# A change to a kernel

A Trainium2 kernel in Tile for eight cores. Each change is traced through the code before it is run; then its result is given, and at the end why.

## The inputs

From the reference program:

~~~python
kernel_name = 'mk_decoder_postln_d1_seqx_r4_c0ace6'
~~~

The reference program's inputs, by name, type and shape, before any split over the cores:

~~~text
x: bfloat16 [4, 512, 256]
ctx_512: bfloat16 [4, 1024, 128]
L0_attn_Wq: bfloat16 [256, 1024]
L0_attn_Wk: bfloat16 [256, 1024]
L0_attn_Wv: bfloat16 [256, 1024]
L0_attn_Wo: bfloat16 [1024, 256]
L0_attn_bo: bfloat16 [256]
L0_xattn_Wk: bfloat16 [256, 256]
L0_xattn_bk: bfloat16 [256]
L0_xattn_Wq: bfloat16 [256, 256]
L0_xattn_bq: bfloat16 [256]
L0_xattn_Wv: bfloat16 [256, 256]
L0_xattn_bv: bfloat16 [256]
L0_xattn_Wck: bfloat16 [128, 256]
L0_xattn_bck: bfloat16 [256]
L0_xattn_Wcq: bfloat16 [256, 256]
L0_xattn_bcq: bfloat16 [256]
L0_xattn_Wcv: bfloat16 [128, 256]
L0_xattn_bcv: bfloat16 [256]
L0_xattn_Wp: bfloat16 [256, 256]
L0_xattn_bp: bfloat16 [256]
L0_ffn_w1: bfloat16 [1024, 256]
L0_ffn_conv_w: bfloat16 [1024, 1, 3]
L0_ffn_conv_b: bfloat16 [1024]
L0_ffn_w2: bfloat16 [256, 1024]
~~~

## The kernel

This version passes the check below. Parts that the changes do not touch are left out, as marked.

~~~python
# ... lines 1 to 3 stand in the diff
import concourse.tile as tile
from concourse import mybir
from concourse.libnrt import (
    PhysicalAddress,
    get_dma_mask_from_physical,
    logical_to_physical_core_id,
)
BF = mybir.dt.bfloat16
F16 = mybir.dt.float16
F32 = mybir.dt.float32
ALU = mybir.AluOpType
ACTF = mybir.ActivationFunctionType
AX = mybir.AxisListType
PE, DVE, POOL, SP, ACT = (
    mybir.EngineType.PE,
    mybir.EngineType.DVE,
    mybir.EngineType.Pool,
    mybir.EngineType.SP,
    mybir.EngineType.Activation,
)
NARM = 512
MAGIC = 1536.0
def input_shard_spec():
    return {}
def _peer(arm, dst_rank):
    base = arm.logical - arm.logical % 8
    phys = logical_to_physical_core_id(base + dst_rank, arm.node_id_4)
# ... lines 31 to 36 stand in the diff
    e0[0, :] = 1.0
    hm = np.zeros((128, 8), np.float32)
    for h in range(8):
        hm[16 * h : 16 * h + 16, h] = 1.0
    masks = np.zeros((2, 128, 2, 64), np.float32)
    i = np.arange(64)[:, None]
    c = np.arange(64)[None, :]
    for p in range(2):
        masks[p, :64, 0] = i <= c
        masks[p, 64:, 0] = i <= c + p - 1
        masks[p, :64, 1] = i <= c - p
        masks[p, 64:, 1] = i <= c
    bf = ml_dtypes.bfloat16
    return np.concatenate([ident, e0, hm], 1).astype(bf), masks.reshape(2, 128, 128).astype(bf)
def kernel(tc, ins, outs):
    nc = tc.nc
    out = outs[0]
    G = [list(range(8))]
# ... lines 55 to 70 stand in the diff
        b_ac, p_ac = pid_ac // 2, pid_ac % 2
        def load_xk(a, s):
            eng, b_, p_ = ((nc.sync, b_sp, p_sp), (nc.scalar, b_ac, p_ac))[s]
            src = xv[bass.ds(b_, 1), bass.ds(p_ if s == 0 else 1 - p_, 1), a]
            eng.dma_start(out=xk[a][64 * s : 64 * s + 64], in_=src.squeeze(0).squeeze(0))
        cst = t_([128, 264], BF, "cst")
        nc.scalar.dma_start(out=cst[:], in_=ctab[:, :])
        def wload(eng, pid, name, key):
            w = t_([128, 2, 512], BF, name)
            eng.dma_start(
                out=w[:],
                in_=ins[key][:, :].rearrange("(k p) n -> p k n", p=128)[:, :, bass.ds((pid % 2) * 512, 512)],
# ... lines 83 to 92 left out
        nc.gpsimd.dma_start(
            out=msk[:].rearrange("p a b -> p (a b)"), in_=mtab[bass.ds(pid_pl % 2, 1)].squeeze(0)
        )
        wo = t_([128, 4, 256], BF, "wo")
        nc.sync.dma_start(
            out=wo[:],
            in_=ins["L0_attn_Wo"][:, :].rearrange("(c k p) n -> c p k n", c=2, p=128)[bass.ds(p_sp, 1)].squeeze(0),
        )
        ctx_sb = t_([128, 8, 128], BF, "ctx_sb")
        nc.sync.dma_start(
            out=ctx_sb[:],
            in_=ins["ctx_512"][:, :, :].rearrange("b (k p) d -> b p k d", p=128)[bass.ds(b_sp, 1)].squeeze(0),
        )
        xo = t_([128, 2, 256], BF, "xo")
        nc.gpsimd.dma_start(
            out=xo[:],
            in_=ins["x"][:, :, :]
            .rearrange("b (t i two) d -> b two i t d", two=2, i=128)[bass.ds(pid_pl // 2, 1), bass.ds(pid_pl % 2, 1)]
            .squeeze(0)
            .squeeze(0),
        )
        bob = t_([128, 256], BF, "bob")
        nc.gpsimd.dma_start(out=bob[:], in_=ins["L0_attn_bo"][:].partition_broadcast(128))
        bias = t_([128, 6, 2], BF, "bias")
        for i, nm in enumerate(["bcq", "bq", "bck", "bk", "bv", "bcv"]):
            nc.gpsimd.dma_start(out=bias[:, i, :], in_=ins[f"L0_xattn_{nm}"][:].rearrange("(g p) -> p g", p=128))
        bpb = t_([128, 256], BF, "bpb")
        nc.gpsimd.dma_start(out=bpb[:], in_=ins["L0_xattn_bp"][:].partition_broadcast(128))
        wck = t_([128, 256], BF, "wck")
        nc.sync.dma_start(out=wck[:], in_=ins["L0_xattn_Wck"][:, :])
        wcv = t_([128, 256], BF, "wcv")
        nc.sync.dma_start(out=wcv[:], in_=ins["L0_xattn_Wcv"][:, :])
        def wload2(eng, name, key):
            w = t_([128, 2, 256], BF, name)
            eng.dma_start(out=w[:], in_=ins[key][:, :].rearrange("(k p) n -> p k n", p=128))
            return w
        wcq = wload2(nc.sync, "wcq", "L0_xattn_Wcq")
        wq2 = wload2(nc.sync, "wq2", "L0_xattn_Wq")
        wk2 = wload2(nc.sync, "wk2", "L0_xattn_Wk")
        wv2 = wload2(nc.sync, "wv2", "L0_xattn_Wv")
        wp = wload2(nc.sync, "wp", "L0_xattn_Wp")
        w1b = t_([128, 256], BF, "w1b")
        nc.sync.dma_start(out=w1b[:], in_=ins["L0_ffn_w1"][bass.ds(pid_sp * 128, 128), :])
        w2b = t_([128, 2, 128], BF, "w2b")
        nc.sync.dma_start(
            out=w2b[:],
            in_=ins["L0_ffn_w2"][:, :].rearrange("(o p) h -> p o h", p=128)[:, :, bass.ds(pid_sp * 128, 128)],
        )
        cwb = t_([128, 3], BF, "cwb")
        nc.sync.dma_start(
            out=cwb[:], in_=ins["L0_ffn_conv_w"][:, :, :].rearrange("h a t -> h (a t)")[bass.ds(pid_sp * 128, 128), :]
        )
        rcv1 = [t_([128, 256], BF, f"rcv1_{t}") for t in range(2)]
        x1Tp = [t_([128, 2, 128], BF, f"x1Tp{t}") for t in range(2)]
        W = t_([128, 257, 2], BF, "W")
        wall = t_([128, 8, 1024], BF, "wall")
        wsr = t_([128, 8, 2], F32, "wsr")
# ... lines 150 to 155 stand in the diff
            nc.vector.memset(PD[i][:, :, 0:64], 0.0)
        V = [t_([128, 8, 65], BF, f"V{k}") for k in range(4)]
        for k in range(4):
            nc.vector.memset(V[k][:, :, 64:65], 1.0)
        for t in range(2):
            nc.vector.memset(Gt[t][:], 0.0)
        nc.vector.memset(W[:], 0.0)
        mhalf = t_([128, 2], F32, "mhalf")
        nc.gpsimd.memset(mhalf[:], -0.5)
        Vc = [t_([128, 2, 16, 17], BF, f"Vc{k}") for k in range(4)]
# ... lines 166 to 170 left out
        ones32 = t_([128, 128], F32, "ones32")
        nc.gpsimd.memset(ones32[:], 1.0)
        cbp = t_([128, 1024], BF, "cbp")
        nc.gpsimd.memset(cbp[:], 0.0)
        nc.gpsimd.dma_start(out=cbp[0:1, :], in_=ins["L0_ffn_conv_b"][None, :])
        ident = cst[:, 0:128]
        e0 = cst[:, 128:256]
        hm = cst[:, 256:264]
        hmB = t_([128, 8, 128], BF, "hmB")
        nc.gpsimd.tensor_copy(out=hmB[:], in_=hm.rearrange("p (h o) -> p h o", o=1).to_broadcast([128, 8, 128]))
        ident16 = t_([128, 128], F16, "ident16")
        nc.gpsimd.tensor_copy(out=ident16[:], in_=ident)
        cnt = {"F": 0, "D": 0}
        def nextP(kind):
            cnt[kind] += 1
            bufs = PF if kind == "F" else PD
            return bufs[cnt[kind] % len(bufs)]
# ... lines 188 to 195 stand in the diff
            s_rcv1 = cc.sems[0:2]
            s_x1 = cc.sems[2:4]
# ... lines 198 to 203 stand in the diff
                    pnc, rid, mask = _peer(arm, r ^ 1)
                    for o, i, sem in parts_fn(r):
                        cc.remote_dma(o, i, remote_sem=sem, pid=pnc, routing_id=rid, dma_engine_mask=mask)
            def psS(name="S"):
                return ps.tile([128, 2, 512], F32, name=name, tag="S")
            def psO(shape, name="O"):
                return ps.tile(shape, F32, name=name, tag="O", bufs=2)
            def psT(shape, dt, name="T"):
                return ps.tile(shape, dt, name=name, tag="T", bufs=2)
            def vcopy(o, i):
# ... lines 214 to 216 left out
            def warm(n):
                st = psT([128, 512], F32, "warm")
                for i in range(n):
                    nc.tensor.matmul(st[:], wz[:, 0:128], wz[:], start=True, stop=True)
            bgq = []
            def bg(n):
                for g in list(bgq):
# ... lines 224 to 230 left out
                    n -= 1 if cost is None else cost
# ... lines 232 to 238 left out
            def drain_until(key):
                while key not in done:
# ... lines 241 to 247 left out
            def step(score, kind, scale, pvs, n_bg, mask=None):
                st = psS()
                score(st)
                if kind == "F":
                    P = nextP("F")
                    nc.scalar.activation(
                        out=P[:].rearrange("p a b -> p (a b)"),
                        in_=st[:].rearrange("p a b -> p (a b)"),
                        func=ACTF.Exp,
                        scale=scale,
                    )
                else:
                    P = nextP("D")
                    nc.scalar.activation(
                        out=P[:, :, 64:128],
                        in_=st[:].rearrange("p a (h c) -> p (a h) c", h=8),
                        func=ACTF.Exp,
                        scale=scale,
# ... lines 266 to 271 left out
                if mask is not None:
                    def apply(P):
                        if kind == "F":
                            v = P[:, :, 0:64]
                            m = mask.rearrange("p (o c) -> p o c", o=1).to_broadcast([128, 8, 64])
                        else:
                            v = P[:, :, 64:128].rearrange("p (a s h) c -> p a s h c", a=2, s=2)
                            m = mask
                        if kind == "F":
                            nc.vector.tensor_tensor(out=v, in0=v, in1=m, op=ALU.mult)
                        else:
                            for a in range(2):
                                nc.vector.tensor_tensor(out=v[:, a], in0=v[:, a], in1=m, op=ALU.mult)
                    pend.append((now[0] + 1, apply, P))
                    lag += 1
                pend.extend([(now[0] + lag, f, P) for f in pvs])
                now[0] += 1
                return P
            def flush(upto=1 << 30):
                todo = [e for e in pend if e[0] <= upto]
                pend[:] = [e for e in pend if e[0] > upto]
                for _, f, P in sorted(todo, key=lambda e: e[0]):
                    f(P)
# ... lines 295 to 297 left out
            def make_xT(a):
                tp = psT([128, 2, 256], BF)
                for k in range(2):
                    for kt in range(2):
                        nc.tensor.transpose(
                            tp[:, kt, k * 128 : k * 128 + 128], xk[a][:, k, kt * 128 : kt * 128 + 128], ident
                        )
                vcopy(xT[a][:], tp[:])
            def proj_bank(a, w, dst, bank, ce, st):
                for j in range(2):
                    hp = 2 * bank + j
                    for kt in range(2):
                        nc.tensor.matmul(
                            st[:, j], w[:, kt, hp * 128 : hp * 128 + 128], xT[a][:, kt], start=kt == 0, stop=kt == 1
                        )
                ce(dst[:, 2 * bank : 2 * bank + 2], st[:])
            def qflat(a):
                return QT[a][:].rearrange("p h k s i -> p h (k s i)")
            def projv(kb, ce):
                a, k = kb // 2, kb % 2
                st = psT([128, 512], F32, "projv")
                for kt in range(2):
                    nc.tensor.matmul(
                        st[:], xT[a][:, kt, k * 128 : k * 128 + 128], wv[:, kt], start=kt == 0, stop=kt == 1
                    )
                ce(V[kb][:, :, 0:64], st[:].rearrange("p (h d) -> p h d", h=8))
            Rall = t_([128, 96], F32, "Rall")
            def mask4(m, n):
                return m.rearrange("p (s o) c -> p s o c", o=1).to_broadcast([128, n, 4, 64])
            def l1_score(s, kb, t):
                def score(st):
                    for hp in range(4):
                        for h in range(2):
                            nc.tensor.matmul(
                                st[:, h, hp * 128 : hp * 128 + 128],
                                KT[kb // 2][64 * h : 64 * h + 64, hp, (kb % 2) * 128 : (kb % 2) * 128 + 128],
                                QT[t][64 * h : 64 * h + 64, hp, :, s, :],
                                start=hp == 0,
                                stop=hp == 3,
                            )
                return score
            def l1_diag_score(t):
                def score(st):
                    for hp in range(4):
                        for h in range(2):
                            nc.tensor.matmul(
                                st[:, h].rearrange("p (s x c) -> p s x c", s=2, x=4)[:, :, hp, :],
# ... lines 345 to 351 left out
            def l1_pv(P, key, kb, s, first, last):
                if first:
                    Oc[key] = [psO([128, 4, 65]) for _ in range(2)]
                O = Oc[key]
# ... lines 356 to 364 left out
            def l1_norm(key):
                s, t = key
                O = Oc[key]
# ... lines 368 to 387 left out
            def ln_stats(z, name):
                st6 = work.tile([128, 6], F32, name=f"st{name}")
                mv = work.tile([128, 2], F32, name=f"mv{name}")
                rs = work.tile([128, 1], F32, name=f"rs{name}")
                nc.vector.bn_stats(out=st6[:], in_=z)
                nc.vector.bn_aggr(out=mv[:], in_=st6[:])
                nc.vector.tensor_scalar(out=mv[:, 1:2], in0=mv[:, 1:2], scalar1=1e-5, scalar2=None, op0=ALU.add)
                nc.gpsimd.tensor_tensor(out=rs[:], in0=mv[:, 1:2], in1=mhalf[:, 0:1], op=ALU.pow)
                return mv, rs
            def ln_apply(o, z, mv, rs):
                nc.vector.tensor_scalar(
                    out=o, in0=z, scalar1=mv[:, 0:1], scalar2=rs[:], op0=ALU.subtract, op1=ALU.mult
                )
            def transpose2(src):
                tp = psT([128, 2, 128], BF)
# ... lines 403 to 405 left out
            def g_qproj(wt, bi, t, qz):
                st = psT([128, 2, 128], F32, "q")
# ... lines 408 to 426 left out
            def g_l1(key, On):
                s, t = key
                yield from later(2)
                tp = psT([128, 4, 128], BF)
# ... lines 431 to 436 left out
                acc = psT([128, 256], F32, "acc")
                for hp in range(4):
                    nc.tensor.matmul(acc[:], OT[:, hp], wo[:, hp], start=hp == 0, stop=hp == 3)
                if s == 1:
# ... lines 441 to 443 left out
                    cc.wait_inc(s_rcv1[t], 16, acquire=[rcv1[t][:]])
# ... lines 445 to 447 left out
                mv, rs = ln_stats(zz[t][:], "1")
# ... lines 449 to 454 left out
                tp = transpose2(x1b)
                vcopy(x1To[t][:], tp[:])
                send(lambda r: [(x1Tp[t][:], x1To[t][:], s_x1[t])])
                cc.wait_inc(s_x1[t], 16, acquire=[x1Tp[t][:]])
# ... lines 459 to 469 left out
            def ctx_half(i, ce=vcopy):
                tp = psT([128, 512], BF)
# ... lines 472 to 474 left out
            def ctx_k(g, i, act=False):
                st = psT([128, 512], F32, "kc")
# ... lines 477 to 483 left out
            def ctx_v(k2, ce=vcopy):
                st = psT([128, 2, 256], F32, "vc")
                for i in range(2):
                    kb = 2 * k2 + i
# ... lines 488 to 509 left out
            bpv = t_([128, 256], F32, "bpv")
# ... lines 511 to 516 left out
            def g_bpv():
                st = psT([128, 256], F32, "bpv")
# ... lines 519 to 577 left out
            def l2_norm(O, t, base, first):
# ... lines 579 to 582 left out
                dst = yc if first else ys
# ... lines 584 to 586 left out
            def out_proj(src, lag):
                tp = transpose2(src[:].rearrange("p h d -> p (h d)"))
# ... lines 589 to 592 left out
                acc = psT([128, 256], F32, "accp")
# ... lines 594 to 596 left out
            def g_cross_out(t):
                yield from later(3)
                acc = yield from out_proj(yc[t], 1)
# ... lines 600 to 607 left out
            def l2_pv(P, key, vmat, h0, n, first, last):
                if first:
                    Oc[key] = psO([128, 16, 17])
                O = Oc[key]
# ... lines 612 to 629 left out
            def g_kv2(t):
# ... lines 631 to 640 left out
                for g in range(2):
                    st = psT([128, 256], F32, "k2")
# ... lines 643 to 650 left out
                for i in range(2):
                    st = psT([128, 256], F32, "v2")
# ... lines 653 to 683 left out
            wmean = t_([128, 2], F32, "wmean")
# ... lines 685 to 689 left out
            def g_wsum():
# ... lines 691 to 694 left out
                inc = cc.remote_dma_broadcast_einops(wsr[:], wsum[:], remote_sem=s_ws, repeat="R p f -> S p R f")
                cc.wait_inc(s_ws, inc, acquire=[wsr[:]])
                yield
            def g_ffn_weights():
                tot = psT([128, 16], F32, "tot")
# ... lines 700 to 720 left out
                for i in range(2):
                    nc.vector.scalar_tensor_tensor(
# ... lines 723 to 727 left out
                        op1=ALU.subtract,
                    )
                yield
                for j in range(3):
                    nc.vector.tensor_scalar(
                        out=wtap[:, j], in0=wqi[0][:], scalar1=cwb[:, j : j + 1], scalar2=None, op0=ALU.mult
                    )
                yield
                yield from later(2)
                tp = psT([128, 8, 128], BF)
                for kt in range(2):
                    for j in range(3):
                        nc.tensor.transpose(tp[:, kt * 3 + j], wtap[:, j, kt * 128 : kt * 128 + 128], ident)
                for dt_ in range(2):
                    nc.tensor.transpose(tp[:, 6 + dt_], wqi[1][:, dt_ * 128 : dt_ * 128 + 128], ident)
                vcopy(wmine[:], tp[:].rearrange("p a b -> p (a b)"))
                inc = cc.remote_dma_broadcast_einops(wall[:], wmine[:], remote_sem=s_wall, repeat="R p f -> S p R f")
                cc.wait_inc(s_wall, inc, acquire=[wall[:]])
# ... lines 746 to 748 left out
            def g_l2_out(t, lag):
                acc = yield from out_proj(ys[t], lag)
                z = work.tile([128, 256], F32, name="z2")
                nc.vector.tensor_tensor(out=z[:], in0=acc[:], in1=x1p[t][:], op=ALU.add)
                mv, rs = ln_stats(z[:], "2")
                zc = work.tile([128, 256], F32, name="zc")
                nc.vector.tensor_scalar(out=zc[:], in0=z[:], scalar1=mv[:, 0:1], scalar2=None, op0=ALU.subtract)
                am = work.tile([128, 5], F32, name="am")
                nc.gpsimd.tensor_scalar(
                    out=am[:, 1:2], in0=rs[:], scalar1=mv[:, 1:2], scalar2=1e-5, op0=ALU.mult, op1=ALU.mult
                )
                nc.vector.tensor_reduce(
                    out=am[:, 0:1], in_=zc[:], axis=AX.X, op=ALU.max, apply_absolute_value=True
                )
                yield
                yield from later(3 * lag)
                nc.vector.tensor_scalar(
                    out=am[:, 2:3], in0=am[:, 0:1], scalar1=am[:, 1:2], scalar2=1.0 / 127, op0=ALU.max, op1=ALU.mult
                )
                nc.vector.reciprocal(out=am[:, 3:4], in_=am[:, 2:3])
                nc.vector.tensor_scalar(
                    out=am[:, 4:5],
                    in0=am[:, 2:3],
                    scalar1=rs[:],
                    scalar2=wmean[:, 0:1],
                    op0=ALU.mult,
                    op1=ALU.mult,
                )
                xr = work.tile([128, 256], F16, name="xr")
                xq = work.tile([128, 256], BF, name="xq")
                nc.vector.tensor_scalar(
                    out=xr[:], in0=zc[:], scalar1=am[:, 3:4], scalar2=MAGIC, op0=ALU.mult, op1=ALU.add
                )
                nc.vector.tensor_scalar(
                    out=xq[:], in0=xr[:], scalar1=MAGIC, scalar2=am[:, 4:5], op0=ALU.subtract, op1=ALU.mult
                )
                yield
                yield from later(2 * lag)
                tp = transpose2(xq)
                vcopy(xqT[t][:], tp[:].rearrange("p k c -> p c k"))
                def wparts(r):
                    o = (1 if r % 2 else 0) + 128 * t
                    return [(W[:, o : o + 128, :], xqT[t][:], s_w[t])]
                send(wparts)
                cc.wait_inc(s_w[t], 16, acquire=[W[:]])
                yield
                nc.vector.tensor_scalar(out=x2[t][:], in0=zc[:], scalar1=rs[:], scalar2=None, op0=ALU.mult)
# ... lines 796 to 799 left out
            for kb in range(8):
                for g in range(2):
                    cross_step(0, kb, g, 2)
                    if (kb, g) == (3, 1):
                        bgq.append(g_qproj(wq2, 1, 0, qzs[0]))
# ... lines 805 to 811 left out
            for kb in range(8):
                for g in range(2):
                    cross_step(1, kb, g, 1)
                    if (kb, g) == (1, 0):
                        drain_until(("c", 0))
                        bgq.append(g_l2_out(0, 1))
                    if (kb, g) == (4, 0):
                        bgq.append(g_qproj(wq2, 1, 1, qzs[1]))
# ... lines 820 to 824 left out
            for kb in range(2):
                for g in range(2):
                    self_step(1, kb, g, 1, False, kb == 1 and g == 1)
# ... lines 828 to 830 left out
            def ffn_mm(t, hh, j):
                c0 = t * 128
                for kt in range(2):
                    lhs = (W[:, c0 : c0 + 128, kt], xqT[t][:, :, kt], W[:, c0 + 1 : c0 + 129, kt])[j]
                    rhs = wall[:, hh * 4 : hh * 4 + 4, (kt * 3 + j) * 128 : (kt * 3 + j) * 128 + 128]
                    nc.tensor.matmul(stf[t, hh], lhs, rhs, start=False, stop=(kt == 1 and j == 2))
            def ffn_bias(t, hh):
                nc.tensor.matmul(stf[t, hh], e0, cbp[:, hh * 512 : hh * 512 + 512], start=True, stop=False)
# ... lines 839 to 842 left out
            sb = [psS("ffn") for _ in range(2)]
# ... lines 844 to 848 left out
            for hh in range(2):
                stf[1, hh] = psO([128, 512], "ffn")[:]
                ffn_bias(1, hh)
            for _ in range(2):
                next(lo)
            for hh in range(2):
                ffn_mm(1, hh, 1)
            for hh in range(2):
                ffn_mm(0, hh, 2)
            for hh in range(2):
                ffn_mm(1, hh, 0)
# ... lines 860 to 865 stand in the diff
                hx[t] = t_([128, 4], F32, f"hx{t}")
                for hh in range(2):
                    th[t, hh] = t_([128, 512], F32, f"th{t}{hh}")
                    h2[t, hh] = t_([128, 512], F32, f"h2{t}{hh}")
                    hr[t, hh] = t_([128, 512], F16, f"hr{t}{hh}")
                    hq[t, hh] = t_([128, 4, 128], BF, f"hq{t}{hh}")
            def f_tanh(t, hh):
                nc.scalar.activation(out=th[t, hh][:], in_=stf[t, hh], func=ACTF.Tanh, scale=0.5)
            def f_h2(t, hh):
                nc.vector.scalar_tensor_tensor(
                    out=h2[t, hh][:], in0=th[t, hh][:], scalar=1.0, in1=stf[t, hh], op0=ALU.add, op1=ALU.mult
                )
            def f_max(t, hh):
                nc.vector.tensor_reduce(
                    out=hm2[t][:, hh : hh + 1], in_=h2[t, hh][:], axis=AX.X, op=ALU.max, apply_absolute_value=True
# ... lines 881 to 883 left out
            def f_scale2(t):
                nc.vector.tensor_scalar(
                    out=hx[t][:, 1:2], in0=hx[t][:, 0:1], scalar1=2e-5, scalar2=1.0 / 127, op0=ALU.max, op1=ALU.mult
                )
            def f_scale3(t):
                nc.vector.reciprocal(out=hx[t][:, 2:3], in_=hx[t][:, 1:2])
            def f_scale4(t):
                nc.vector.tensor_scalar(
                    out=hx[t][:, 3:4],
                    in0=hx[t][:, 1:2],
                    scalar1=wmean[:, 1:2],
                    scalar2=0.5,
                    op0=ALU.mult,
                    op1=ALU.mult,
                )
            def f_round(t, hh, act):
                if act:
                    nc.scalar.activation(
                        out=hr[t, hh][:], in_=h2[t, hh][:], func=ACTF.Identity, bias=magic[:], scale=hx[t][:, 2:3]
                    )
                else:
                    nc.vector.tensor_scalar(
                        out=hr[t, hh][:], in0=h2[t, hh][:], scalar1=hx[t][:, 2:3], scalar2=MAGIC, op0=ALU.mult, op1=ALU.add
                    )
            fo = [sb[t][:, 1, 0:256] for t in range(2)]
            def f_quant(t, hh, act):
                tp = psT([128, 4, 128], F16, "ht")
                for ho in range(4):
                    nc.tensor.transpose(tp[:, ho], hr[t, hh][:, ho * 128 : ho * 128 + 128], ident16[:])
                if act:
                    nc.scalar.activation(out=hq[t, hh][:], in_=tp[:], func=ACTF.Copy, bias=-MAGIC)
                else:
                    nc.vector.tensor_scalar(out=hq[t, hh][:], in0=tp[:], scalar1=-MAGIC, scalar2=None, op0=ALU.add)
            def f_w2(t, hh):
                for ho in range(4):
                    nc.tensor.matmul(
                        fo[t],
                        hq[t, hh][:, ho],
                        wall[:, hh * 4 + ho, 768:1024],
# ... lines 923 to 925 left out
            def ffn_out(t):
                z3 = work.tile([128, 256], F32, name="z3")
                nc.vector.scalar_tensor_tensor(
                    out=z3[:], in0=fo[t], scalar=hx[t][:, 3:4], in1=x2[t][:], op0=ALU.mult, op1=ALU.add
                )
                mv, rs = ln_stats(z3[:], "3")
                ob = Gt[t][:, 0, :]
                ln_apply(ob, z3[:], mv, rs)
                for arm in tc.SwitchCoreId([POOL], n=NARM):
                    r = arm.logical % 8
                    if r:
                        pnc, rid, mask = _peer(arm, 0)
                        cc.remote_dma(
# ... lines 939 to 950 stand in the diff
                nc.scalar.dma_start(out=ov[t, :, 2:4], in_=gv[:, 2:4])
            warm(7)
            for t in range(2):
                for hh in range(2):
                    f_tanh(t, hh)
            f_h2(0, 0)
            f_max(0, 0)
# ... lines 958 to 963 stand in the diff
            f_max(1, 0)
            f_scale3(0)
            f_round(0, 0, True)
            f_round(0, 1, True)
            f_h2(1, 1)
            f_scale4(0)
            f_max(1, 1)
            f_quant(0, 0, True)
            f_scale1(1)
            f_scale2(1)
            f_scale3(1)
            f_round(1, 0, False)
            f_round(1, 1, False)
            f_scale4(1)
            f_quant(0, 1, True)
            f_w2(0, 0)
            f_quant(1, 0, True)
            f_w2(0, 1)
# ... lines 982 to 986 stand in the diff
~~~

## The check

Each version is built for the chip and then run in the instruction-level simulator with its race detector on. The run must end, and the outputs must be finite and agree with the reference within bounds. A version can fail by a data race, a semaphore race, a deadlock, NaN or inf, wrong values, a read of memory that it has not written, or a refusal by the build. The simulator fills memory that was never written with NaN and refuses most reads of bytes that still belong to an earlier tile. Tile gives a tile its slot at its first write; tiles of one tag take their slots in the order in which the code first writes them, while other ready work may be reordered; a deadlock over slots is found when the kernel is built. The race detector takes semaphore waits and drains, with what follows from them, as order. Queue order serves between TensorE's matmuls and transposes, except in the row-tile case below; on another engine it does not order a compute instruction's write after an earlier compute instruction's read, whatever the distance. It also counts as data races, when nothing orders them, two engines on one PSUM bank and 32-partition quadrant, reads included; two matmuls from different row tiles of one tiling mode into one bank and quadrant; and two Pool instructions in which different Q7 cores both read or both write the same 16 partitions, the cores being counted from each operand's start partition. A wait on an engine's compute instruction covers its earlier compute instructions. Most reads of SBUF or PSUM bytes last written under another tensor's name are refused, padding included.

## Change 1, to the kernel above

~~~diff
--- before.py
+++ after.py
@@ -1,3 +1,4 @@
+from contextlib import ExitStack
 import ml_dtypes
 import numpy as np
 import concourse.bass as bass
@@ -31,6 +32,12 @@
     pa = PhysicalAddress.from_phys(phys, node_id=arm.node_id_4)
     mask = get_dma_mask_from_physical(arm.pa.phys, phys)
     return pa.pnc, pa.rid, mask
+def _total(arm):
+    total = 0
+    for q in range(1, 8):
+        ph = logical_to_physical_core_id(arm.logical + q, arm.node_id_4)
+        total += bin(get_dma_mask_from_physical(ph, arm.pa.phys)).count("1")
+    return total
 def _constants():
     ident = np.eye(128, dtype=np.float32)
     e0 = np.zeros((128, 128), np.float32)
@@ -55,16 +62,20 @@
     consts_np, masks_np = _constants()
     ctab = nc.inline_tensor(consts_np, name="ctab")
     mtab = nc.inline_tensor(masks_np, name="mtab")
+    ntab = nc.inline_tensor(np.triu(np.full((128, 128), -1e30, np.float32), 1), name="ntab")
     pid_sp = nc.sync.partition_id()
     pid_ac = nc.scalar.partition_id()
     pid_pl = nc.gpsimd.partition_id()
     with (
-        tc.sbuf_pool(name="big", bufs=1) as big,
+        tc.sbuf_pool(name="keep", bufs=1) as keep,
         tc.sbuf_pool(name="work", bufs=2) as work,
         tc.psum_pool(name="ps", bufs=2) as ps,
+        ExitStack() as scratch,
     ):
+        big = scratch.enter_context(tc.sbuf_pool(name="big", bufs=1))
+        kept = "mhalf wall wmean cbp cst ident16 bias bpv bob wck wcv wcq wq2 wk2 wv2 wp".split()
         def t_(shape, dt, name):
-            return big.tile(shape, dt, name=name)
+            return (keep if name in kept else big).tile(shape, dt, name=name)
         xk = [t_([128, 2, 256], BF, f"xk{a}") for a in range(2)]
         xv = ins["x"][:, :, :].rearrange("b (a kb i two) d -> b two a i kb d", two=2, i=64, a=2)
         b_sp, p_sp = pid_sp // 2, pid_sp % 2
@@ -150,6 +161,8 @@
         Gt = [t_([128, 8, 256], BF, f"G{t}") for t in range(2)]
         PF = [t_([128, 8, 128], BF, f"PF{i}") for i in range(4)]
         PD = [t_([128, 16, 128], BF, f"PD{i}") for i in range(2)]
+        flg = t_([128, 8], F32, "flg")
+        nc.vector.memset(flg[:], 96.0)
         wz = t_([128, 512], BF, "wz")
         nc.vector.memset(wz[:], 0.0)
         for i in range(2):
@@ -188,8 +201,8 @@
         with (
             tc.collective(
                 replica_groups=G,
-                shared_outs=[rcv1[0][:], rcv1[1][:], x1Tp[0][:], x1Tp[1][:], W[:], wall[:], wsr[:], Gt[0][:], Gt[1][:]],
-                sems=10,
+                shared_outs=[rcv1[0][:], rcv1[1][:], x1Tp[0][:], x1Tp[1][:], W[:], wall[:], wsr[:], Gt[0][:], Gt[1][:], flg[:]],
+                sems=11,
             ) as cc,
             tc.manual_schedule(),
         ):
@@ -198,6 +211,7 @@
             s_w = cc.sems[4:6]
             s_wall, s_ws = cc.sems[6:8]
             s_g = cc.sems[8:10]
+            s_flag = cc.sems[10]
             def send(parts_fn):
                 for arm in tc.SwitchCoreId([POOL], n=NARM):
                     r = arm.logical % 8
@@ -860,6 +874,36 @@
                 ffn_mm(1, hh, 2)
             magic = t_([128, 1], F32, "magic")
             nc.gpsimd.memset(magic[:], MAGIC)
+            def flag_send():
+                ok = t_([128, 96], F32, "ok")
+                ok2 = t_([128, 96], F32, "ok2")
+                nc.vector.tensor_scalar(out=ok[:], in0=Rall[:], scalar1=1e-30, scalar2=None, op0=ALU.is_ge)
+                nc.vector.scalar_tensor_tensor(
+                    out=ok2[:], in0=Rall[:], scalar=1e30, in1=ok[:], op0=ALU.is_le, op1=ALU.mult
+                )
+                cnt_ = t_([128, 1], F32, "cnt_")
+                nc.vector.tensor_reduce(out=cnt_[:], in_=ok2[:], axis=AX.X, op=ALU.add)
+                for arm in tc.SwitchCoreId([POOL], n=NARM):
+                    r = arm.logical % 8
+                    if r:
+                        pnc, rid, mask = _peer(arm, 0)
+                        cc.remote_dma(
+                            flg[:, r : r + 1], cnt_[:], remote_sem=s_flag, pid=pnc, routing_id=rid, dma_engine_mask=mask
+                        )
+                    else:
+                        cc.wait_inc(s_flag, _total(arm), acquire=[flg[:]])
+                return cnt_
+            def flag_sum(cnt_):
+                tot = psT([128, 9], F32, "ftot")
+                nc.tensor.matmul(tot[:, 0:8], ones32[:], flg[:], start=True, stop=False)
+                nc.tensor.matmul(tot[:, 8:9], ones32[:], cnt_[:], start=False, stop=True)
+                fmin = t_([128, 1], F32, "fmin")
+                nc.vector.tensor_reduce(out=fmin[:], in_=tot[:], axis=AX.X, op=ALU.min)
+                fint = t_([128, 1], mybir.dt.int32, "fint")
+                nc.vector.tensor_scalar(
+                    out=fint[:], in0=fmin[:], scalar1=128.0 * 96, scalar2=None, op0=ALU.is_lt
+                )
+                return fint
             th, h2, hx, hr, hq = {}, {}, {}, {}, {}
             hm2 = [t_([128, 2], F32, f"hm2{t}") for t in range(2)]
             for t in range(2):
@@ -939,12 +983,7 @@
                             Gt[t][:, r, :], ob, remote_sem=s_g[t], pid=pnc, routing_id=rid, dma_engine_mask=mask
                         )
                     else:
-                        base = arm.logical
-                        total = 0
-                        for q in range(1, 8):
-                            ph = logical_to_physical_core_id(base + q, arm.node_id_4)
-                            total += bin(get_dma_mask_from_physical(ph, arm.pa.phys)).count("1")
-                        cc.wait_inc(s_g[t], total, acquire=[Gt[t][:]])
+                        cc.wait_inc(s_g[t], _total(arm), acquire=[Gt[t][:]])
                 ov = out[:, :, :].rearrange("b (t i two) d -> t i b (two d)", two=2, i=128)
                 gv = Gt[t][:].rearrange("p (b two) d -> p b (two d)", two=2)
                 nc.sync.dma_start(out=ov[t, :, 0:2], in_=gv[:, 0:2])
@@ -958,6 +997,7 @@
             f_h2(0, 1)
             f_max(0, 1)
             run(lo)
+            cnt_ = flag_send()
             f_scale1(0)
             f_h2(1, 0)
             f_scale2(0)
@@ -982,5 +1022,286 @@
             f_quant(1, 1, False)
             f_w2(1, 0)
             f_w2(1, 1)
+            fint = flag_sum(cnt_)
             ffn_out(0)
+            unsafe = nc.values_load(fint[0:1, 0:1], min_val=0, max_val=1)
             ffn_out(1)
+        def fallback(fb, fw):
+            def load(name, key, k):
+                shape = [128, k, ins[key].shape[1]]
+                w = fb.tile(shape, BF, name=f"f_{name}")
+                nc.sync.dma_start(out=w[:], in_=ins[key][:, :].rearrange("(k p) n -> p k n", p=128))
+                return w
+            fwq, fwk, fwv = (load(n, f"L0_attn_W{n}", 2) for n in "qkv")
+            fwo = load("o", "L0_attn_Wo", 8)
+            negm = fb.tile([128, 128], F32, name="f_negm")
+            nc.sync.dma_start(out=negm[:], in_=ntab[:, :])
+            hmf = fb.tile([128, 8], F32, name="f_hmf")
+            nc.vector.tensor_copy(out=hmf[:], in_=hm)
+            def f_layernorm(o, z):
+                mv, rs = ln_stats(z, "f")
+                ln_apply(o, z, mv, rs)
+            def attend(scores, n, diag, scale, vals, d, o):
+                st = psS("f_s")
+                sf = st[:].rearrange("p a b -> p (a b)")
+                scores(st)
+                sm = fw.tile([128, 1024], F32, name="f_sm")
+                nc.vector.tensor_scalar(out=sm[:, 0:n], in0=sf[:, 0:n], scalar1=scale, scalar2=None, op0=ALU.mult)
+                if diag:
+                    nc.vector.tensor_tensor(out=sm[:, n - 128 : n], in0=sm[:, n - 128 : n], in1=negm[:], op=ALU.add)
+                stat = fw.tile([128, 4], F32, name="f_stat")
+                nc.vector.tensor_reduce(out=stat[:, 0:1], in_=sm[:, 0:n], axis=AX.X, op=ALU.max)
+                nc.vector.tensor_scalar(out=stat[:, 1:2], in0=stat[:, 0:1], scalar1=-1.0, scalar2=None, op0=ALU.mult)
+                P = fw.tile([128, 1024], BF, name="f_P")
+                nc.scalar.activation(
+                    out=P[:, 0:n], in_=sm[:, 0:n], func=ACTF.Exp, bias=stat[:, 1:2], accum_out=stat[:, 2:3]
+                )
+                nc.vector.reciprocal(out=stat[:, 3:4], in_=stat[:, 2:3])
+                nb = n // 128
+                PT = fw.tile([128, 8, 128], BF, name="f_PT")
+                for k0 in range(0, nb, 4):
+                    k1 = min(nb, k0 + 4)
+                    tp = psT([128, 4, 128], BF, "f_tp")
+                    for k in range(k0, k1):
+                        nc.tensor.transpose(tp[:, k - k0], P[:, k * 128 : k * 128 + 128], ident)
+                    nc.vector.tensor_copy(out=PT[:, k0:k1], in_=tp[:, 0 : k1 - k0])
+                O = psO([128, d], "f_O")
+                for k in range(nb):
+                    nc.tensor.matmul(O[:], PT[:, k], vals(k), start=k == 0, stop=k == nb - 1)
+                nc.vector.tensor_scalar(out=o, in0=O[:], scalar1=stat[:, 3:4], scalar2=None, op0=ALU.mult)
+            def proj_t(w, src, nk, g, n0, dst, bcol):
+                st = psT([128, 512], F32, "f_pr")
+                for kt in range(nk):
+                    nc.tensor.matmul(
+                        st[:], w[:, kt, g * 128 : g * 128 + 128], src[:, kt, n0 : n0 + 512], start=kt == 0, stop=kt == nk - 1
+                    )
+                if bcol is None:
+                    nc.vector.tensor_copy(out=dst, in_=st[:])
+                else:
+                    nc.vector.tensor_scalar(out=dst, in0=st[:], scalar1=bcol, scalar2=None, op0=ALU.add)
+            def transpose_rows(src, dst, nkt):
+                for t in range(4):
+                    for k0 in range(0, nkt, 4):
+                        k1 = min(nkt, k0 + 4)
+                        tp = psT([128, 4, 128], BF, "f_tr")
+                        for kt in range(k0, k1):
+                            nc.tensor.transpose(tp[:, kt - k0], src[:, t, kt * 128 : kt * 128 + 128], ident)
+                        nc.vector.tensor_copy(out=dst[:, k0:k1, t * 128 : t * 128 + 128], in_=tp[:, 0 : k1 - k0])
+            with tc.For_i(0, 4) as b:
+                xn = fb.tile([128, 4, 256], BF, name="f_xn")
+                nc.sync.dma_start(
+                    out=xn[:],
+                    in_=ins["x"][:, :, :].rearrange("b (t p) d -> b p t d", p=128)[bass.ds(b, 1)].squeeze(0),
+                )
+                cn = fb.tile([128, 8, 128], BF, name="f_cn")
+                nc.sync.dma_start(
+                    out=cn[:],
+                    in_=ins["ctx_512"][:, :, :].rearrange("b (k p) d -> b p k d", p=128)[bass.ds(b, 1)].squeeze(0),
+                )
+                xt = fb.tile([128, 2, 512], BF, name="f_xt")
+                transpose_rows(xn, xt, 2)
+                kt_ = fb.tile([128, 8, 512], BF, name="f_kt")
+                qt_ = fb.tile([128, 8, 512], BF, name="f_qt")
+                v_ = fb.tile([128, 4, 1024], BF, name="f_v")
+                for g in range(8):
+                    proj_t(fwk, xt, 2, g, 0, kt_[:, g], None)
+                    proj_t(fwq, xt, 2, g, 0, qt_[:, g], None)
+                for kb in range(4):
+                    for n in range(2):
+                        st = psT([128, 512], F32, "f_pv")
+                        for kt in range(2):
+                            nc.tensor.matmul(
+                                st[:],
+                                xt[:, kt, kb * 128 : kb * 128 + 128],
+                                fwv[:, kt, n * 512 : n * 512 + 512],
+                                start=kt == 0,
+                                stop=kt == 1,
+                            )
+                        nc.vector.tensor_copy(out=v_[:, kb, n * 512 : n * 512 + 512], in_=st[:])
+                on = fb.tile([128, 4, 1024], BF, name="f_on")
+                for h in range(16):
+                    hp, r0 = h // 2, 64 * (h % 2)
+                    for t in range(4):
+                        n = 128 * (t + 1)
+                        def scores(st):
+                            nc.tensor.matmul(
+                                st[:, 0, 0:n],
+                                qt_[r0 : r0 + 64, hp, t * 128 : t * 128 + 128],
+                                kt_[r0 : r0 + 64, hp, 0:n],
+                                start=True,
+                                stop=True,
+                            )
+                        attend(
+                            scores, n, True, 0.125, lambda k: v_[:, k, 64 * h : 64 * h + 64], 64, on[:, t, 64 * h : 64 * h + 64]
+                        )
+                ont = fb.tile([128, 8, 512], BF, name="f_ont")
+                transpose_rows(on, ont, 8)
+                xa = fb.tile([128, 4, 256], F32, name="f_xa")
+                xab = fb.tile([128, 4, 256], BF, name="f_xab")
+                def project(src, w, nk, t):
+                    acc = psT([128, 256], F32, "f_acc")
+                    for k in range(nk):
+                        nc.tensor.matmul(
+                            acc[:], src[:, k, t * 128 : t * 128 + 128], w[:, k], start=k == 0, stop=k == nk - 1
+                        )
+                    return acc
+                for t in range(4):
+                    acc = project(ont, fwo, 8, t)
+                    z = fw.tile([128, 256], F32, name="f_z")
+                    nc.vector.tensor_tensor(out=z[:], in0=acc[:], in1=xn[:, t], op=ALU.add)
+                    nc.vector.tensor_tensor(out=z[:], in0=z[:], in1=bob[:], op=ALU.add)
+                    f_layernorm(xa[:, t], z[:])
+                    nc.vector.tensor_copy(out=xab[:, t], in_=xa[:, t])
+                transpose_rows(xab, xt, 2)
+                q2 = fb.tile([128, 2, 512], BF, name="f_q2")
+                qc = fb.tile([128, 2, 512], BF, name="f_qc")
+                k2 = fb.tile([128, 2, 512], BF, name="f_k2")
+                kc = fb.tile([128, 2, 1024], BF, name="f_kc")
+                ct = fb.tile([128, 1, 1024], BF, name="f_ct")
+                for k0 in range(0, 8, 4):
+                    tp = psT([128, 4, 128], BF, "f_tc")
+                    for k in range(4):
+                        nc.tensor.transpose(tp[:, k], cn[:, k0 + k], ident)
+                    nc.vector.tensor_copy(
+                        out=ct[:, 0, k0 * 128 : k0 * 128 + 512], in_=tp[:].rearrange("p a b -> p (a b)")
+                    )
+                for g in range(2):
+                    proj_t(wq2, xt, 2, g, 0, q2[:, g], bias[:, 1, g : g + 1])
+                    proj_t(wcq, xt, 2, g, 0, qc[:, g], bias[:, 0, g : g + 1])
+                    proj_t(wk2, xt, 2, g, 0, k2[:, g], bias[:, 3, g : g + 1])
+                    for i in range(2):
+                        proj_t(
+                            wck[:].rearrange("p (k n) -> p k n", k=1),
+                            ct,
+                            1,
+                            g,
+                            i * 512,
+                            kc[:, g, i * 512 : i * 512 + 512],
+                            bias[:, 2, g : g + 1],
+                        )
+                v2 = fb.tile([128, 4, 256], BF, name="f_v2")
+                vc = fb.tile([128, 8, 256], BF, name="f_vc")
+                for kb in range(4):
+                    acc = project(xt, wv2, 2, kb)
+                    nc.vector.tensor_copy(out=v2[:, kb], in_=acc[:])
+                for kb in range(8):
+                    acc = psT([128, 256], F32, "f_vcp")
+                    nc.tensor.matmul(acc[:], ct[:, 0, kb * 128 : kb * 128 + 128], wcv[:], start=True, stop=True)
+                    nc.vector.tensor_copy(out=vc[:, kb], in_=acc[:])
+                yf = fb.tile([128, 4, 2, 256], BF, name="f_y")
+                for h in range(16):
+                    g = h // 8
+                    q2z = fw.tile([128, 512], BF, name="f_q2z")
+                    qcz = fw.tile([128, 512], BF, name="f_qcz")
+                    for dst, src in ((q2z, q2), (qcz, qc)):
+                        nc.vector.tensor_scalar(
+                            out=dst[:], in0=src[:, g], scalar1=hmf[:, h % 8 : h % 8 + 1], scalar2=None, op0=ALU.mult
+                        )
+                    for t in range(4):
+                        n = 128 * (t + 1)
+                        def scores(st):
+                            nc.tensor.matmul(
+                                st[:, 0, 0:n], q2z[:, t * 128 : t * 128 + 128], k2[:, g, 0:n], start=True, stop=True
+                            )
+                        def scores_c(st):
+                            for i in range(2):
+                                nc.tensor.matmul(
+                                    st[:, i],
+                                    qcz[:, t * 128 : t * 128 + 128],
+                                    kc[:, g, i * 512 : i * 512 + 512],
+                                    start=True,
+                                    stop=True,
+                                )
+                        hs = slice(16 * h, 16 * h + 16)
+                        attend(scores, n, True, 0.25, lambda k: v2[:, k, hs], 16, yf[:, t, 0, hs])
+                        attend(scores_c, 1024, False, 0.25, lambda k: vc[:, k, hs], 16, yf[:, t, 1, hs])
+                yt = fb.tile([128, 4, 512], BF, name="f_yt")
+                transpose_rows(yf[:].rearrange("p t s d -> p t (s d)"), yt, 4)
+                xqp = fb.tile([128, 2, 514], BF, name="f_xqp")
+                nc.vector.memset(xqp[:], 0.0)
+                xn2 = fb.tile([128, 4, 256], F32, name="f_xn2")
+                def quant(src, floor, n, name):
+                    am = fw.tile([128, 4], F32, name=f"f_am{name}")
+                    nc.vector.tensor_reduce(
+                        out=am[:, 0:1], in_=src, axis=AX.X, op=ALU.max, apply_absolute_value=True
+                    )
+                    nc.vector.tensor_scalar(
+                        out=am[:, 1:2], in0=am[:, 0:1], scalar1=floor, scalar2=1.0 / 127, op0=ALU.max, op1=ALU.mult
+                    )
+                    nc.vector.reciprocal(out=am[:, 2:3], in_=am[:, 1:2])
+                    r_ = fw.tile([128, n], F16, name=f"f_r{name}")
+                    nc.vector.tensor_scalar(
+                        out=r_[:], in0=src, scalar1=am[:, 2:3], scalar2=MAGIC, op0=ALU.mult, op1=ALU.add
+                    )
+                    return r_, am
+                for t in range(4):
+                    acc = psT([128, 256], F32, "f_accp")
+                    for k in range(4):
+                        nc.tensor.matmul(
+                            acc[:], yt[:, k, t * 128 : t * 128 + 128], wp[:, k % 2], start=k == 0, stop=k == 3
+                        )
+                    z = fw.tile([128, 256], F32, name="f_z")
+                    nc.vector.tensor_tensor(out=z[:], in0=acc[:], in1=xa[:, t], op=ALU.add)
+                    nc.vector.tensor_tensor(out=z[:], in0=z[:], in1=bpv[:], op=ALU.add)
+                    f_layernorm(xn2[:, t], z[:])
+                    xr, am = quant(xn2[:, t], 1e-5, 256, "x")
+                    nc.vector.tensor_tensor(out=am[:, 3:4], in0=am[:, 1:2], in1=wmean[:, 0:1], op=ALU.mult)
+                    xq = fw.tile([128, 256], BF, name="f_xq")
+                    nc.vector.tensor_scalar(
+                        out=xq[:], in0=xr[:], scalar1=MAGIC, scalar2=am[:, 3:4], op0=ALU.subtract, op1=ALU.mult
+                    )
+                    tp = psT([128, 2, 128], BF, "f_tq")
+                    for kt in range(2):
+                        nc.tensor.transpose(tp[:, kt], xq[:, kt * 128 : kt * 128 + 128], ident)
+                    nc.vector.tensor_copy(out=xqp[:, :, t * 128 + 1 : t * 128 + 129], in_=tp[:])
+                for t in range(4):
+                    st = psS("f_ffn")
+                    for hh in range(2):
+                        nc.tensor.matmul(st[:, hh], e0, cbp[:, hh * 512 : hh * 512 + 512], start=True, stop=False)
+                        for kt in range(2):
+                            for j in range(3):
+                                nc.tensor.matmul(
+                                    st[:, hh],
+                                    xqp[:, kt, t * 128 + j : t * 128 + j + 128],
+                                    wall[:, hh * 4 : hh * 4 + 4, (kt * 3 + j) * 128 : (kt * 3 + j) * 128 + 128],
+                                    start=False,
+                                    stop=kt == 1 and j == 2,
+                                )
+                    sf = st[:].rearrange("p a b -> p (a b)")
+                    th_ = fw.tile([128, 1024], F32, name="f_th")
+                    nc.scalar.activation(out=th_[:], in_=sf, func=ACTF.Tanh, scale=0.5)
+                    hh2 = fw.tile([128, 1024], F32, name="f_h2")
+                    nc.vector.scalar_tensor_tensor(
+                        out=hh2[:], in0=th_[:], scalar=1.0, in1=sf, op0=ALU.add, op1=ALU.mult
+                    )
+                    hr_, am = quant(hh2[:], 2e-5, 1024, "h")
+                    nc.vector.tensor_scalar(
+                        out=am[:, 3:4], in0=am[:, 1:2], scalar1=wmean[:, 1:2], scalar2=0.5, op0=ALU.mult, op1=ALU.mult
+                    )
+                    hq_ = fw.tile([128, 8, 128], BF, name="f_hq")
+                    for k0 in range(0, 8, 4):
+                        tp = psT([128, 4, 128], F16, "f_th16")
+                        for k in range(4):
+                            nc.tensor.transpose(tp[:, k], hr_[:, (k0 + k) * 128 : (k0 + k) * 128 + 128], ident16[:])
+                        nc.vector.tensor_scalar(
+                            out=hq_[:, k0 : k0 + 4], in0=tp[:], scalar1=-MAGIC, scalar2=None, op0=ALU.add
+                        )
+                    fo_ = psO([128, 256], "f_fo")
+                    for k in range(8):
+                        nc.tensor.matmul(fo_[:], hq_[:, k], wall[:, k, 768:1024], start=k == 0, stop=k == 7)
+                    z = fw.tile([128, 256], F32, name="f_z")
+                    nc.vector.scalar_tensor_tensor(
+                        out=z[:], in0=fo_[:], scalar=am[:, 3:4], in1=xn2[:, t], op0=ALU.mult, op1=ALU.add
+                    )
+                    ob_ = fw.tile([128, 256], BF, name="f_ob")
+                    f_layernorm(ob_[:], z[:])
+                    nc.sync.dma_start(
+                        out=out[:, :, :].rearrange("b (t p) d -> b t p d", p=128)[bass.ds(b, 1), t].squeeze(0), in_=ob_[:]
+                    )
+        scratch.close()
+        with (
+            tc.If(unsafe != 0),
+            tc.sbuf_pool(name="fb", bufs=1) as fb,
+            tc.sbuf_pool(name="fw", bufs=2) as fw,
+        ):
+            fallback(fb, fw)
~~~

### Trace

1. Hunks, in diff order.
 - Import: `ExitStack`. `_total(arm)`: the mask popcount moved out of `ffn_out`.
 - Pools: `ntab` constant; pool `keep` comes first and `big` is now last, inside `scratch`; `t_` routes 17 names to `keep`.
 - `flg` [128,8] F32, memset to 96.0.
 - Collective: `flg[:]` added to `shared_outs`, `sems=11`, `s_flag = cc.sems[10]`.
 - `flag_send`: `ok`, `ok2`, `cnt_`, reads of `Rall`, remote writes into `flg`. `flag_sum`: `ftot` in tag T, then `fmin`, `fint`.
 - `ffn_out`: calls `_total(arm)`.
 - Tail: `flag_send` after `run(lo)`, `flag_sum` before `ffn_out(0)`, `values_load` between the two `ffn_out` calls.
 - `fallback` under `tc.If(unsafe != 0)`, after `scratch.close()`, with pools `fb` and `fw`.

2. `_total`. The removed code had `base = arm.logical` and summed masks for q = 1..7. The new one uses `arm.logical + q` with the same arguments. Both calls sit in the `else` arm where r = 0, so the ids are identical. The count for `s_g[t]` does not change.

3. Which tiles does `fallback` read from outside? `ident`, `hm` and `e0` are slices of `cst`; the rest are `ident16`, `bias`, `bpv`, `bob`, `wck`, `wcv`, `wcq`, `wq2`, `wk2`, `wv2`, `wp`, `wall`, `wmean`, `cbp`, and `mhalf` through `ln_stats`. Every one is in `kept`. `MAGIC` is a Python constant, and the tile `magic` in `big` is not read there. `work` and `ps` stay open. No read of a released tile remains.

4. Pool order. Opened: keep, work, ps, big. `scratch.close()` closes the last opened one, after the collective block has ended; `fb` and `fw` then open and close inside. This is last in, first out, and the later automatic exit of `scratch` finds nothing left.

5. Does `Rall` hold 96 written columns when `flag_send` reads it? The writing lines are left out. The shapes give layer 1: keys (s, t), 4 of them, each with two `psO([128, 4, 65])`, 8 heads, so 32. Layer 2: `[128, 16, 17]`, two t, cross and self, so 64. 32 + 64 = 96, the tile's width. `run(lo)` precedes the call and both layers' attention ends before it. The counts agree; the exact slices are unseen.

6. Flag values. A sane reciprocal gives `is_ge` 1e-30 → 1, `is_le` 1e30 → 1, product 1. `cnt_` is 96 per partition. On core 0, `flg` column 0 keeps the memset's 96 and columns 1..7 receive 96 from cores 1..7. On the others all eight columns keep 96. Every column sum is 128 × 96 = 12288, exact in fp32, and `is_lt` 12288 gives 0. By the comparisons alone, NaN or inf in `Rall` would fail one and lower the count.

7. `s_flag`. Senders r = 1..7 each write `flg[:, r : r + 1]`, disjoint 4-byte columns, on core 0. Its one wait is `cc.wait_inc(s_flag, _total(arm), acquire=[flg[:]])`, which expects the same total as the Gt gather that uses the same mask. Nothing else increments or waits on `s_flag`. An intermediate value cannot satisfy it, since the full sum is demanded. The memset precedes the collective block, as it does for W and Gt, which are remote targets too.

8. Can core 0's Pool wait block a sender? Core 1 needs core 0's `wparts` sends and the broadcasts. Those are issued by generators finished by `run(lo)`, ahead of `flag_send` in the Pool stream under `manual_schedule`. Cores 1..7 send without waiting for core 0 in this arm. No cycle forms.

9. `flag_sum`. Operands: `ones32` F32 [128,128] against `flg` F32 [128,8] and `cnt_` [128,1]. The first matmul has start=True, the second writes column 8 with start=False. Would column 8 add to stale data? The Trainium skill's PSUM page says a first matmul clears the bits over the whole 2 KiB bank in the quadrants written, and a later one without the flag overwrites where the bit is clear. M = 128 covers all four quadrants, so column 8 is overwritten. If fp32 takes several passes, the later ones add to the first. DVE then reads nine columns, all written, as its only PSUM input. `ftot` needs one T slot, whose previous `ht` user has been consumed by `f_quant`; `fo` lies in tag S, untouched.

10. `values_load` reads `fint[0:1, 0:1]`, int32, written just before by DVE; min 0 and max 1 match the comparison. `fint` lives in `big`, still open. The value is in registers before `scratch.close()`, so the If does not read freed bytes.

11. Space in the fallback, bytes per partition. `keep`: 16384 + 2048 + 528 + 256 + 24 + 1024 + 3·512 + 5·1024 + 16 = 26936. `fb`: weights 16384, masks 544, `xn`/`cn`/`xt` 6144, five 8192-byte tiles 40960, `xa`/`xab` 6144, `q2`/`qc`/`k2` 6144, `kc` 4096, `ct`/`v2` 4096, `vc`/`yf`/`yt` 12288, `xqp` 2056, `xn2` 4096: 102952. `fw`: about 25.2 KB × 2 = 50.4 KB. That is near 180 KB of about 212,800 bytes, leaving over 32 KB for `work`, whose visible tiles are about 1 KB or less each. The complete `work` list is left out, but the margin is wide. The main phase grows by about 1 KB.

12. PSUM in the fallback. S is 2 × 2 banks, O 2 × 1, T 2 × 1: eight, with every new shape no larger than its tag (`[128, 512]` F32 at most for T).

13. Row tiles in the fallback: `qt_[r0 : r0 + 64]` alternates r0 = 0 and 64. Head 1, t = 0 takes the S slot of head 0, t = 2, which DVE has read in between, so the slot's release orders them. Head 0 and head 1 never share a live bank.

14. Slots in the fallback: `attend` uses one S tile, up to two T tiles one after another, and one O tile, each consumed before the next. `fw` names have two slots and at most one or two live. `fb` names are first written once per traced body. `xt` is rewritten through the same tile after its readers, a tracked dependence. No slot cycle is visible.

15. Legality of the fallback, since it is built even if skipped. Transposes write their input's dtype (BF to BF, F16 to F16). No Pool operand is in PSUM; DVE instructions take one PSUM tensor at most. `accum_out` is F32 and the bf16 scalars resemble `cwb` in the passing code; the skill's VectorE page allows a [P,1] scalar at its own dtype. Matmul outputs are at most 512 columns. Closures such as `scores` and the lambdas are called at once, so late binding of `n`, `t` and `h` does no harm.

16. At run time `unsafe` is 0 on every core, so the block is skipped and `out` keeps the normal path's DMAs; its rewriting of `out` cannot race in this run.

17. Weighing: no fault followed from the printed lines. The riskiest new access is the `Rall` read, closed by the 96-column count and its place after `run(lo)`; next is the start=False write to column 8, closed by the bank-wide clear. The remaining doubt is the build of a large loop inside a conditional. The forecast is a pass.

Verdict before the run: it passes the check (chance of passing: 75 in 100).

### Result

The version deadlocked.

~~~text
concourse.bass_interp.DeadlockException: Deadlock detected!
Tile f_v_6341 (needed by I-6409, InstTensorCopy from kernel.py::1120) is waiting for a slot of tag 'f_v' (without tag= or offset=, a tile's tag is its name) of pool 'fb' (bufs=1); all of that tag's slots are held by f_v_6298.
Tile f_pv_6414 (needed by I-6415, InstMatmult from kernel.py::1113) is waiting for a slot of tag 'T' of pool 'ps' (bufs=2); all of that tag's slots are held by f_pv_6406, f_pv_6410.
Tile f_s_6561 (needed by I-6562, InstMatmult from kernel.py::1127) is waiting for a slot of tag 'S' of pool 'ps' (bufs=2); all of that tag's slots are held by f_s_6523, f_s_6541.
Tile f_stat_6482 (needed by I-6483, InstTensorReduce from kernel.py::1053) is waiting for a slot of tag 'f_stat' (without tag= or offset=, a tile's tag is its name) of pool 'fw' (bufs=2); all of that tag's slots are held by f_stat_6444, f_stat_6462.
Tile f_sm_6525 (needed by I-6526, InstTensorScalarPtr from kernel.py::1049) is waiting for a slot of tag 'f_sm' (without tag= or offset=, a tile's tag is its name) of pool 'fw' (bufs=2); all of that tag's slots are held by f_sm_6479, f_sm_6501.
If the tiles on a line above must be live at the same time, raise bufs= for their tag or give some of them another tag.
Core 0, ins I-6416, InstMatmult from kernel.py::1113 deadlocked waiting for instruction I-6415, InstMatmult from kernel.py::1113 to start in instruction I-6416
Core 0, ins I-6417, InstTensorCopy from kernel.py::1120 deadlocked waiting for instruction I-6416, InstMatmult from kernel.py::1113 to complete in instruction I-6417
Core 0, ins I-6419, InstMatmult from kernel.py::1113 deadlocked waiting for instruction I-6415, InstMatmult from kernel.py::1113 to start in instruction I-6419
Core 0, ins I-6421, InstTensorCopy from kernel.py::1120 deadlocked waiting for instruction I-6420, InstMatmult from kernel.py::1113 to complete in instruction I-6421
[cut]
~~~

## Trying a fix

`load(n, ...)` names its weights `f_{name}`, so `fwv` is `f_v`; the loop tile `v_` is also named `f_v`. Pool `fb` has `bufs=1`, and both share one slot. `f_v_6298` is the weight. `f_v_6341` is `v_`, whose first write, copy I-6409, needs that slot, but later `f_pv` matmuls still read `fwv`. Copies stall, so `f_pv_6406` and `f_pv_6410` keep both T slots and I-6415 cannot start. Attention proceeds until its value products need `v_`: the `f_stat`, `f_sm` and `f_s` lines are followers. The shown instruction waits follow too; the message is cut. The change added both names. The weights and `v_` must be live together, so `v_` needs its own tag; `bufs=2` would enlarge both slots. Checked against `f_q`, `f_k`, `f_o`, no other printed `fb` name collides.

~~~diff
--- before.py
+++ after.py
@@ -1103,5 +1103,5 @@
                 kt_ = fb.tile([128, 8, 512], BF, name="f_kt")
                 qt_ = fb.tile([128, 8, 512], BF, name="f_qt")
-                v_ = fb.tile([128, 4, 1024], BF, name="f_v")
+                v_ = fb.tile([128, 4, 1024], BF, name="f_vrows")
                 for g in range(8):
                     proj_t(fwk, xt, 2, g, 0, kt_[:, g], None)
~~~

With its own slot `v_` accepts its first copy while `fwv` stays readable, so the T slots drain and attention can release `f_stat`, `f_sm` and S. The shared slot was 8192 bytes; the weight now takes 4096 beside it, a sum that the near 180 KB of step 11 already included. The main risk is a second fault later in the loop or in the conditional's build, hidden by this early stop. No other tag cycle appears, so a pass is likely. Chance of passing: 80 in 100.

The patched version passed the check.

The passing run confirms that separate slots for `fwv` and `v_` end the deadlock, and that no second build fault was hidden behind it. It does not show the fallback's values, since trace step 16 expects the block to be skipped, and the patched version was not run on a chip. Two sentences before the run need correcting. Attention stops earlier than its value products: the transposes of `P` into `f_tp` need T slots, and the `f_pv` tiles come before them in that tag. And `bufs=2` would not enlarge a slot, since the tag's slot is already 8192 bytes; for this tag it would add a second slot of that size, where the weight needs only 4096. The patch cures the fault for the check. It gives up 4096 bytes per partition and nothing of the change. The f-string in `load` is the other place where the names could be parted; no printed try tested it.

## Why change 1 failed

The message states the deciding rule: without `tag=` or `offset=` a tile's tag is its name, so equal names in one pool share its slots. With `bufs=1` the second tile gets the slot only when the first has had its last use. Here the later `f_pv` matmuls, which still read the first tile, need T slots that only the copies into the second tile free, so neither can go first. Before the change neither `load` nor the pool `fb` existed, and the names passed to `t_` in the printed lines differ.

On a chip. The build stops while the instructions are being ordered, so no program exists and nothing reaches a chip.

The trace in hindsight. Step 14 is the false one that hid the fault. It says "`fb` names are first written once per traced body" and "No slot cycle is visible", without expanding the f-string in `load` for n = "v". Setting that name beside the literal ones in the loop body would have shown the shared slot.

Step 11 counted four weights and `v_` as separate space, a layout that the failing code does not have. Its `fb` sum is 4096 bytes too large for that code, and right for the patched version. Step 1 miscounts as well: it says 17 names go to `keep`, but the `kept` string holds 16, the ones that step 11 adds up.

Step 8 treats core 0's `cc.wait_inc` as a Pool wait; by default it only declares a count that later uses of `flg` wait for. Step 17's pass falls with step 14, although it placed the remaining doubt rightly, in the build of the fallback.

To carry over. When a change adds tiles named by an f-string to a pool with `bufs=1`, expand every name and compare it with the literal names in that pool: without `tag=` or `offset=` equal names share a slot, and two that must be live together deadlock.
